# Two-layer decoder: self-attention, retention, cross-attention and two mixture-of-experts feed-forwards

A Trainium2 kernel in Tile, and a series of changes to it. Each change is traced through the code, then its result is given.

The kernel keeps the residual stream of 2,048 tokens in SBUF as 16 tiles `xs[i]` of `[128, 256]`, and every sublayer adds its result into them. Layer 0 runs self-attention, cross-attention and a capacity-limited expert layer; layer 1 runs chunked retention, cross-attention and an expert layer made of 23 blocks of 256 slots. Work is written as generators that `together` advances one step per round, so that several chunks or groups overlap, while Tile derives the semaphores from the tiles that each instruction reads and writes. The router picks two experts per token, `slot_lists` turns the choices into row indices by one-hot matmuls, and indirect DMAs from GpSimd gather token rows and scatter the weighted expert outputs into the DRAM tiles `made0` and `made1`. `add_results` reads both output rows of each token back and adds them to `xs[i]`, and the last loop stores `xs[i]` into `out`.

## The inputs

The reference program's inputs, by name, type and shape:

~~~text
x: float32 [2, 1024, 256]
ctx_1024: float32 [2, 64, 256]
mask_1x1xSxS2_bk0: bool [1, 1, 1024, 64]
mask_Bx1x1xS2_bf1: bool [2, 1, 1, 64]
L0_attn_Wq: float32 [256, 256]
L0_attn_Wk: float32 [256, 256]
L0_attn_Wv: float32 [256, 256]
L0_attn_Wo: float32 [256, 256]
L0_attn_quadrant_weights: float32 [4]
L0_xattn_Wq: float32 [256, 256]
L0_xattn_bq: float32 [256]
L0_xattn_Wk: float32 [256, 256]
L0_xattn_bk: float32 [256]
L0_xattn_Wv: float32 [256, 256]
L0_xattn_bv: float32 [256]
L0_xattn_Wo: float32 [256, 256]
L0_xattn_bo: float32 [256]
L0_ffn_router_weight: float32 [8, 256]
L0_ffn_ff_pre_act_weight: float32 [8, 1024, 256]
L0_ffn_gate_weight: float32 [8, 1024, 256]
L0_ffn_ff_post_act_weight: float32 [8, 256, 1024]
L1_attn_WQ: float32 [16, 16, 256]
L1_attn_WK: float32 [16, 16, 256]
L1_attn_WV: float32 [16, 16, 256]
L1_attn_WO: float32 [256, 256]
L1_attn_gamma: float32 [256]
L1_attn_beta: float32 [256]
L1_xattn_Wq: float32 [256, 256]
L1_xattn_bq: float32 [256]
L1_xattn_Wk: float32 [256, 256]
L1_xattn_bk: float32 [256]
L1_xattn_Wv: float32 [256, 256]
L1_xattn_bv: float32 [256]
L1_xattn_Wo: float32 [256, 256]
L1_xattn_bo: float32 [256]
L1_ffn_gate_w: float32 [256, 8]
L1_ffn_gate_b: float32 [8]
L1_ffn_w1: float32 [8, 256, 1024]
L1_ffn_b1: float32 [8, 1024]
L1_ffn_w2: float32 [8, 1024, 256]
L1_ffn_b2: float32 [8, 256]
~~~

## The kernel

This version passes the check below. Parts that the changes do not touch are left out, as marked.

~~~python
from contextlib import ExitStack
import numpy as np
import concourse.bass as bass
import concourse.tile as tile
from concourse import mybir
from concourse._compat import with_exitstack
F32 = mybir.dt.float32
BF16 = mybir.dt.bfloat16
FR = mybir.dt.float32r
I32 = mybir.dt.int32
U8 = mybir.dt.uint8
AF = mybir.ActivationFunctionType
ALU = mybir.AluOpType
AX = mybir.AxisListType
PSUM = bass.MemoryType.PSUM
DRAM = bass.MemoryType.DRAM
P = 128
B, S, D = 2, 1024, 256
H, DH = 16, 16
S2 = 64
NT = B * S // P
TB = S // P
KD = D // P
E, FF = 8, 1024
NF = FF // P
CAP = 640
CT = CAP // P
FC = E * CAP
BLK = 256
NB = 23
EPS_LN = 1e-5
EPS_W = 1.1920929e-07
def _columns(*widths):
    at, n = {}, 0
    for name, w in widths:
        at[name] = (n, n + w)
        n += w
    return at, n
_PACK, NPACK = _columns(
    ("ident", 128), ("idx", 8), ("rev", 8), ("hi", 128), ("blk8", 8), ("half", 2),
    ("iota", 128), ("pid", 1), ("who", 32),
)
_DECAY, NDECAY = _columns(("bmd", 256), ("dec", 2), ("odd", 2))
def constants():
    p = np.arange(P)
    packed = np.zeros((P, NPACK), np.float32)
    decay = np.zeros((P, NDECAY), np.float32)
    def put(name, a):
        c, at = (packed, _PACK) if name in _PACK else (decay, _DECAY)
        lo, hi = at[name]
        c[:, lo:hi] = np.asarray(a).reshape(P, hi - lo)
    put("ident", np.eye(P))
    gamma = 1.0 - 2.0 ** (-5.0 - np.arange(H, dtype=np.float64))
    row = gamma[np.arange(2)[None, :] * 8 + p[:, None] // DH]
    put("dec", row**P)
    same = (p[:, None] // DH) == (p[None, :] // DH)
    put("bmd", same[:, None, :] * (row**P)[:, :, None])
    put("odd", np.stack([p // DH % 2 == 0, p // DH % 2 == 1], 1))
    put("idx", np.broadcast_to(np.arange(8), (P, 8)))
    put("rev", np.broadcast_to(8 - np.arange(8), (P, 8)))
    put("hi", p[None, :] > p[:, None])
    put("iota", np.broadcast_to(p, (P, P)))
    put("pid", p)
    r_, i_ = np.arange(2)[:, None], np.arange(NT)[None, :]
    put("who", 1 + r_ * B * S + i_ * P + p[:, None, None])
    put("blk8", (p[:, None] // 16) == np.arange(8)[None, :])
    put("half", (p[:, None] // 64) == np.arange(2)[None, :])
    angle = (np.float32(10.0) ** (np.float32(-4.0) * (np.arange(0, DH, 2, dtype=np.float32) / np.float32(DH)))).astype(np.float32)
    na = (np.arange(S, dtype=np.float32)[:, None] * angle[None, :]).astype(np.float64)
    cs, sn = np.cos(na), np.sin(na)
    grow = gamma[None, :] ** p[:, None]
    decay2 = np.stack([grow, 1.0 / grow], 1)
    def turned(t):
        t = t.reshape(TB, P, 1, 1, DH) * decay2[None, :, :, :, None]
        return t.reshape(TB, P, 2 * D)
    turn = np.stack([turned(np.repeat(cs, 2, 1)), turned(np.stack([-sn, sn], -1).reshape(S, DH))], 2)
    turn = turn.reshape(TB * P, 4 * D).astype(np.float32)
    digits = np.array([d << (27 - 3 * n) for n in range(10) for d in range(8)], np.int32)
    return packed, decay, turn, np.ascontiguousarray(np.broadcast_to(digits, (P, 80)))
@with_exitstack
def decoder(ctx: ExitStack, tc: tile.TileContext, a: dict, out: bass.AP):
    nc = tc.nc
    V, A, G, T = nc.vector, nc.scalar, nc.gpsimd, nc.tensor
    cp = ctx.enter_context(tc.tile_pool(name="cp", bufs=1))
    wts = ctx.enter_context(tc.tile_pool(name="wts", bufs=1))
    nrm = ctx.enter_context(tc.tile_pool(name="nrm", bufs=4))
    dr = ctx.enter_context(tc.tile_pool(name="dr", bufs=1, space=DRAM))
    banks = {}
    def psum(name):
        return banks["pool"].tile([P, 512], F32, tag="sm", name=name)
    xall = cp.tile([P, NT, D], F32, name="xall")
    xs = [xall[:, i, :] for i in range(NT)]
    pack = cp.tile([P, NPACK], F32, tag="pack", name="pack")
    nc.scalar.dma_start(pack, a["pack"])
    def load_x(i, n):
        nc.sync.dma_start(
            xall[:, i : i + n, :], a["x"][i * P : (i + n) * P, :].rearrange("(t p) d -> p t d", p=P)
        )
    def const(name):
        lo, hi = _PACK[name]
        return pack[:, lo:hi]
    ident = const("ident")
    def weight(name, tag, pool=None):
        tag = tag if pool else {"wq": "w0", "wk": "w1", "wv": "w0", "wo": "w1"}[tag]
        w = (pool or wts).tile([P, KD, D], F32, tag=tag, name=name, bufs=8 if pool else None)
        nc.sync.dma_start(w, a[name].rearrange("(k p) n -> p k n", p=P))
        return w
    def column(name, n=KD):
        w = cp.tile([P, n], F32, tag=name, name=name)
        nc.scalar.dma_start(w, a[name])
        return w
    def spread(name, n):
        w = cp.tile([P, n], F32, tag=name, name=name)
        nc.scalar.dma_start(w, a[name].partition_broadcast(P))
        return w
    mhalf = cp.tile([P, H], F32, tag="mhalf", name="mhalf")
    G.memset(mhalf, -0.5)
    def layernorm(i, pool, tag, name):
        st = nrm.tile([P, 6], F32, tag="st", name=f"st_{name}")
        V.bn_stats(st, xs[i])
        mv = nrm.tile([P, 2], F32, tag="mv", name=f"mv_{name}")
        V.bn_aggr(mv, st)
        rs = nrm.tile([P, 1], F32, tag="rs", name=f"rs_{name}")
        G.tensor_scalar_add(rs, mv[:, 1:2], EPS_LN)
        G.tensor_tensor(rs, rs, mhalf[:, 0:1], ALU.pow)
        xn = pool.tile([P, D], F32, tag=tag, name=f"xn_{name}")
        V.tensor_scalar(xn, xs[i], mv[:, 0:1], rs, ALU.subtract, ALU.mult)
        return xn
    def normalised(tiles, pool, tag, name):
        n = len(tiles)
        mv = nrm.tile([P, n, 2], F32, tag="mv", name=f"mv_{name}")
        for j, i in enumerate(tiles):
            st = nrm.tile([P, 6], F32, tag="st", name=f"st_{name}_{i}")
            V.bn_stats(st, xs[i])
            V.bn_aggr(mv[:, j, :], st)
        rs = nrm.tile([P, n], F32, tag="rs", name=f"rs_{name}")
        G.tensor_scalar_add(rs, mv[:, :, 1], EPS_LN)
        G.tensor_tensor(rs, rs, mhalf[:, 0:n], ALU.pow)
        for j, i in enumerate(tiles):
            xn = pool.tile([P, D], F32, tag=tag, name=f"xn_{name}_{i}", bufs=2 if tag == "xc" else 3)
            V.tensor_scalar(xn, xs[i], mv[:, j, 0:1], rs[:, j : j + 1], ALU.subtract, ALU.mult)
            yield i, xn
    def split(pool, tag, src, name, bufs=None, rounder=None, taker=None):
        shape = list(src.shape)
        hi = pool.tile(shape, FR, tag=f"{tag}h", name=f"{name}h", bufs=bufs)
        lo = pool.tile(shape, FR, tag=f"{tag}l", name=f"{name}l", bufs=bufs)
        (rounder or A.copy)(hi, src)
        (taker or V).tensor_tensor(lo, src, hi.bitcast(F32), ALU.subtract)
        return hi, lo
    def halved(b, name, xtp):
        hi = xtp.tile([P, KD, S], FR, tag="xh", name=f"xh_{name}_{b}", bufs=1)
        lo = xtp.tile([P, KD, S], FR, tag="xl", name=f"xl_{name}_{b}", bufs=1)
# ... lines 153 to 163 left out
    def product(out_, l, r, n=KD):
        todo = [(u, v, k) for u, v in ((1, 0), (0, 1), (0, 0)) for k in range(n)]
        for i, (u, v, k) in enumerate(todo):
            T.matmul(out_, l(u, k), r(v, k), start=i == 0, stop=i == len(todo) - 1)
    def attention():
        with ExitStack() as st:
            big = st.enter_context(tc.tile_pool(name="big", bufs=3, space=PSUM))
            acc = st.enter_context(tc.tile_pool(name="acc", bufs=1, space=PSUM))
            sm = st.enter_context(tc.tile_pool(name="sm", bufs=4, space=PSUM))
            banks["pool"] = sm
            sp = st.enter_context(tc.tile_pool(name="at1", bufs=1))
            s2 = st.enter_context(tc.tile_pool(name="at2", bufs=2))
# ... lines 176 to 180 left out
            id16 = sp.tile([P, P], BF16, name="id16")
            V.tensor_copy(id16, ident)
            def mixed_keys():
                qm = sp.tile([P, 1], F32, name="qm")
                V.tensor_reduce(qm, qw, AX.X, ALU.max, negate=True)
                qe = sp.tile([P, 4], F32, name="qe")
                A.activation(qe, qw, AF.Exp, bias=qm)
                qs_ = sp.tile([P, 1], F32, name="qs")
# ... lines 189 to 191 left out
                wkm = sp.tile([P, KD, D], F32, name="wkm")
# ... lines 193 to 195 left out
                for r in range(2):
                    mix = s2.tile([P, KD * H, hh], F32, name=f"mix{r}", tag="mix")
# ... lines 198 to 203 left out
            NS = 6 * DH
            stacks = []
            for r in range(3):
                q = [sp.tile([NS + 3, 4, 512], BF16, name=f"qstack{r}_{n}") for n in range(2)]
                k = sp.tile([NS + 3, 4, S], BF16, name=f"kstack{r}")
# ... lines 209 to 212 left out
            def project(b, m, side):
                w, order = ((wq, (0, 0, 0, 1, 1, 2)), (wk, (0, 1, 2, 0, 1, 0)))[side]
                pc = s2.tile([P, 3, S], BF16, tag=f"pc{side}", bufs=2, name=f"pc{side}_{b}_{m}")
                for n in range(2):
# ... lines 217 to 222 left out
                    r1 = s2.tile([P, 512], F32, tag="r1", name=f"r1_{b}_{m}_{side}_{n}")
# ... lines 224 to 232 left out
                away = dr.tile([3, P, S], BF16, name=f"away{side}_{b}_{m}")
# ... lines 234 to 247 left out
            def values(b):
                vg = []
                for g in range(4):
                    v = s2.tile([P, TB, 4, 32], F32, tag="vg", name=f"vg{b}_{g}", bufs=5)
# ... lines 252 to 267 left out
            def maxima(u, i):
                t, n, j = i // 8, i // 4 % 2, i % 4
                if i % 32 == 0:
                    shifts[u] = s2.tile([P, 4, 4, 2], F32, tag="mx", name=f"mx{u}_{t}")
# ... lines 272 to 280 left out
            def shift(u, n):
                neg = s2.tile([P, 16], F32, tag="neg", name=f"neg{u}_{n}")
# ... lines 283 to 285 left out
                parts = s2.tile([P, 3, 16], BF16, tag="np", name=f"np{u}_{n}")
# ... lines 287 to 290 left out
                ps = sm.tile([48, P], BF16, tag="sm", name=f"psh{u}_{n}")
                T.transpose(ps, parts.rearrange("p r x -> p (r x)"), id16)
                sh = s2.tile([48, P], BF16, tag="sh", name=f"sh{u}_{n}")
                A.copy(sh, ps)
                away = dr.tile([3, 4, 512], BF16, name=f"shift{u}_{n}")
# ... lines 296 to 299 left out
            def ahead(n):
                for _ in range(min(n, len(queue))):
                    maxima(*queue.pop(0))
            post, prep = [], []
            def step():
                for work in (post, prep):
                    while work:
                        if next(work[0], work) is not work:
                            break
                        work.pop(0)
            def weigh(u, n, o, kt, es):
# ... lines 311 to 316 left out
                if kt == TB - 1:
                    osb = s2.tile([P, 512], F32, tag="osb", name=f"osb{u}_{n}")
                    A.copy(osb, o)
                    post.append(normalise(u, n, osb))
            def normalise(u, n, osb):
                b, g = units[u]
                if g == 0 and n == 0:
                    on[b] = s2.tile([P, TB, H, DH], F32, tag="on", name=f"on{b}", bufs=1)
# ... lines 325 to 327 left out
                rd = s2.tile([P, 4, 4], F32, tag="rd", name=f"rd{u}_{n}")
# ... lines 329 to 350 left out
            def attend(u, n):
                b, g = units[u]
                qs, ks = stacks[u % 3]
                o = acc.tile([P, 512], F32, tag="acc", name=f"o{u}_{n}")
                for kt in range(TB):
                    es = []
                    for j in range(4):
                        sc = big.tile([P, 512], F32, tag="big", name=f"sc{u}_{kt}_{j}_{n}")
# ... lines 359 to 361 left out
                        e = s2.tile([P, 512], F32, tag="es", name=f"es{u}_{kt}_{j}_{n}", bufs=8)
# ... lines 363 to 371 left out
            def finished(g):
                try:
                    while True:
                        next(g)
                except StopIteration as end:
                    return end.value
            def all_of(*gens):
                for g in gens:
                    for _ in g:
                        pass
# ... lines 382 to 393 left out
            def second_row():
                xT[1] = yield from halved(1, "at", sp)
                for m in range(2):
                    for side in range(2):
                        yield from project(1, m, side)
                        yield
# ... lines 400 to 408 left out
    def cross(st, pre, mask_of):
        sp = st.enter_context(tc.tile_pool(name=f"{pre}1", bufs=1))
        s2 = st.enter_context(tc.tile_pool(name=f"{pre}2", bufs=2))
# ... lines 412 to 421 left out
        kT = sp.tile([P, KD, P], F32, name=f"{pre}kT")
# ... lines 423 to 431 left out
        for b in range(B):
            kk = s2.tile([P, 2, 8, S2], F32, tag="at", name=f"{pre}kk{b}", bufs=4)
# ... lines 434 to 445 left out
            vs = s2.tile([P, D], F32, tag="vs", name=f"{pre}vs{b}")
            V.tensor_tensor(vs, ps[:, 0:D], bv, ALU.add)
            vv = sp.tile([P, 8, 2, DH], F32, name=f"{pre}vb{b}")
# ... lines 449 to 453 left out
        def group(b, n, after):
            tiles = [b * TB + 2 * n + tt for tt in range(2)]
            name = f"{pre}{b}_{n}"
            xh = s2.tile([P, KD, 2 * P], FR, tag="xh", name=f"xh{name}", bufs=1)
            xl = s2.tile([P, KD, 2 * P], FR, tag="xl", name=f"xl{name}", bufs=1)
# ... lines 459 to 469 left out
            qT = s2.tile([P, 2, 2 * P], F32, tag="qT", name=f"qT{name}", bufs=1)
# ... lines 471 to 480 left out
            for tt in range(2):
                tok = slice(tt * P, (tt + 1) * P)
                nm = f"{name}_{tt}"
                at = s2.tile([P, H, S2], F32, tag="at", name=f"at{nm}", bufs=4)
                mx = s2.tile([P, H], F32, tag="mx", name=f"mx{nm}")
# ... lines 486 to 498 left out
                sm_ = s2.tile([P, H], F32, tag="sum", name=f"sum{nm}")
# ... lines 500 to 505 left out
            aT = s2.tile([P, 8, 2 * P], F32, tag="aT", name=f"aT{name}", bufs=1)
# ... lines 507 to 515 left out
            oT = s2.tile([P, 2, 2 * P], F32, tag="oT", name=f"oT{name}", bufs=1)
# ... lines 517 to 536 left out
    def mask0(pool):
        raw = pool.tile([P, TB, S2], U8, name="mask0r")
        nc.scalar.dma_start(raw, a["mask0"].rearrange("(t p) s -> p t s", p=P))
        off = pool.tile([P, TB, S2], U8, name="mask0o")
        V.tensor_scalar(off, raw, 0.0, None, ALU.is_equal)
        low = pool.tile([P, 1], F32, name="mask0l")
        V.memset(low, -1000.0)
        def masked(sc, qp, kb, m, tok, b, t):
            product(sc, lambda r, _: qp[r][:, m, tok], lambda r, _: kb[r][:, m, :], 1)
            V.copy_predicated(
                sc.rearrange("p (h s) -> p h s", s=S2), off[:, t].unsqueeze(1).to_broadcast([P, 8, S2]),
                low.unsqueeze(2).to_broadcast([P, 8, S2]),
            )
        return masked
    def mask1(pool):
        raw = pool.tile([1, B, S2], U8, name="mask1r")
        nc.scalar.dma_start(raw, a["mask1"].rearrange("(o b s) -> o b s", o=1, b=B))
        mk = pool.tile([1, B, S2], F32, name="mask1m")
        V.tensor_copy(mk, raw)
        row = pool.tile([1, B, 8, S2], FR, name="mask1n")
        for h in range(8):
            V.tensor_scalar(row[:, :, h], mk, -1.0, 2.0**100, ALU.add, ALU.mult)
        one = pool.tile([1, P], FR, name="mask1one")
        V.tensor_copy(one, const("who")[0:1, 0:1].to_broadcast([1, P]))
        def masked(sc, qp, kb, m, tok, b, t):
            T.matmul(sc, one, row[:, b].rearrange("p h s -> p (h s)"), start=True, stop=False)
            for u, v in ((1, 0), (0, 1), (0, 0)):
                T.matmul(sc, qp[u][:, m, tok], kb[v][:, m, :], start=False, stop=(u, v) == (0, 0))
        return masked
    def together(rounds):
        rounds, running = iter(rounds), []
        while True:
            new = next(rounds, None)
            if new is None and not running:
                return
            running = [r for r in running if next(r, running) is not running]
            for r in new or ():
                if next(r, running) is not running:
                    running.append(r)
    def bc8(m):
        return m.unsqueeze(2).to_broadcast([P, NT, E])
    def e8(name):
        lo, hi = _PACK[name]
        return pack[:, lo:hi].unsqueeze(1).to_broadcast([P, NT, E])
    def router(pool, pre, rw):
        lg = pool.tile([P, NT, E], F32, name=f"{pre}lg")
        rows = dr.tile([B * S, D], F32, name=f"{pre}rows")
        def score(tiles):
            xns = list(normalised(tiles, nrm, "xr", f"{pre}{tiles[0]}"))
            for i, xn in xns:
                nc.sync.dma_start(rows[i * P : (i + 1) * P, :], xn)
            yield
            xTs = []
            for i, xn in xns:
                ps = psum(f"{pre}pl{i}")
                for k in range(KD):
                    T.transpose(ps[:, k * P : (k + 1) * P], xn[:, k * P : (k + 1) * P], ident)
                xT = nrm.tile([P, KD, P], F32, tag="xT", name=f"{pre}xT{i}", bufs=2)
                A.copy(xT, ps[:, 0:D].rearrange("p (k n) -> p k n", k=KD))
                xTs.append(xT)
            yield
            for (i, _), xT in zip(xns, xTs):
                ps = psum(f"{pre}lg{i}")[:, 0:E]
                for k in range(KD):
                    T.matmul(ps, xT[:, k, :], rw[:, k, :], start=k == 0, stop=k == KD - 1)
                A.copy(lg[:, i, :], ps)
        return score, lg, rows
    def top2(pool, lg, name):
        def small(tag, n=E):
            return pool.tile([P, NT, n] if n > 1 else [P, NT], F32, name=f"{name}{tag}")
        m = small("m", 1)
        V.reduce_max(m, lg, AX.X)
        pr = small("p")
        V.tensor_tensor(pr, lg, bc8(m), ALU.subtract)
        A.activation(pr, pr, AF.Exp)
        s = small("s", 1)
        V.reduce_sum(s, pr, AX.X)
        V.reciprocal(s, s)
        V.tensor_tensor(pr, pr, bc8(s), ALU.mult)
        hots = []
        ws = pool.tile([P, 2, NT], F32, name=f"{name}w")
        for r in range(2):
            V.reduce_max(ws[:, r], pr, AX.X)
            hot = small(f"h{r}")
            V.tensor_tensor(hot, pr, bc8(ws[:, r]), ALU.is_equal)
            V.tensor_tensor(hot, hot, e8("rev"), ALU.mult)
            f = small(f"f{r}", 1)
            V.reduce_max(f, hot, AX.X)
            V.tensor_tensor(hot, hot, bc8(f), ALU.is_equal)
            if r == 0:
                rest = small("rest")
                V.scalar_tensor_tensor(rest, hot, -2.0, pr, ALU.mult, ALU.add)
                pr = rest
            hots.append(hot)
        over_sum(pool, ws, f"{name}o")
        return hots, ws
    def over_sum(pool, ws, name):
        tot = pool.tile([P, NT], F32, name=f"{name}tot")
        V.tensor_tensor(tot, ws[:, 0], ws[:, 1], ALU.add)
        V.tensor_scalar(tot, tot, EPS_W, None, ALU.max)
        V.reciprocal(tot, tot)
        V.tensor_tensor(ws, ws, tot.unsqueeze(1).to_broadcast([P, 2, NT]), ALU.mult)
    def before(pool, m, name):
# ... lines 640 to 643 left out
        c = [pool.tile([P, NT, E], F32, name=f"{name}c{n}") for n in range(2)]
# ... lines 645 to 655 left out
    def chosen(pool, hots, table, name):
        out_ = pool.tile([P, 2, NT], F32, name=name)
        for r in range(2):
            t = pool.tile([P, NT, E], F32, name=f"{name}t{r}")
            V.tensor_tensor(t, hots[r], table, ALU.mult)
            V.reduce_sum(out_[:, r], t, AX.X)
        return out_
    def slot_lists(pool, keep, slot, ws, groups, name):
        si = pool.tile([P, 2 * NT], I32, name=f"{name}si")
        V.tensor_copy(si, slot.rearrange("p r i -> p (r i)"))
        at = pool.tile([P, 2, 2 * NT], I32, name=f"{name}at")
        V.tensor_scalar(at[:, 0], si, 7, None, ALU.logical_shift_right)
        V.tensor_scalar(at[:, 1], si, 127, None, ALU.bitwise_and)
        af = pool.tile([P, 2, 2 * NT], F32, name=f"{name}af")
        V.tensor_copy(af, at)
        shape = [P, 2 * NT, groups]
        col = pool.tile(shape, F32, name=f"{name}col")
# ... lines 673 to 676 left out
        vals = pool.tile([P, 2 * NT, 2, groups], F32, name=f"{name}vals")
# ... lines 678 to 682 left out
        for n in range(2 * NT):
            row = pool.tile([P, P], F32, tag=f"{name}row", name=f"{name}row{n}", bufs=8)
            V.tensor_scalar(row, const("iota"), af[:, 1, n : n + 1], None, ALU.is_equal)
            T.matmul(
                ps, row, vals[:, n].rearrange("p v g -> p (v g)"), start=n == 0, stop=n == 2 * NT - 1
            )
        w = keep.tile([P, groups], F32, name=f"{name}w")
        A.copy(w, ps[:, groups : 2 * groups])
        who = pool.tile([P, groups], F32, name=f"{name}who")
        V.tensor_scalar(who, ps[:, 0:groups], -1.0, 0.0, ALU.add, ALU.max)
        none = pool.tile([P, groups], F32, name=f"{name}none")
        V.tensor_scalar(none, ps[:, 0:groups], 0.0, float(4 * B * S), ALU.is_equal, ALU.mult)
        tok = keep.tile([P, groups], I32, name=f"{name}tok")
        V.tensor_copy(tok, who)
        V.tensor_scalar(tok, tok, B * S - 1, None, ALU.bitwise_and)
        dst = keep.tile([P, groups], I32, name=f"{name}dst")
        V.tensor_tensor(dst, who, none, ALU.add)
        return tok, dst, w
    def gathered(pool, rows, tok, groups, name, bufs=2):
        n = len(groups)
        hi = pool.tile([P, KD, n * P], FR, tag="xh", name=f"xh{name}", bufs=bufs)
        lo = pool.tile([P, KD, n * P], FR, tag="xl", name=f"xl{name}", bufs=bufs)
        for j, g in enumerate(groups):
            xe = pool.tile([P, D], F32, tag="xe", name=f"xe{name}_{j}", bufs=6)
            G.indirect_dma_start(
                out=xe, out_offset=None, in_=rows,
                in_offset=bass.IndirectOffsetOnAxis(ap=tok[:, g : g + 1], axis=0),
            )
            ps = psum(f"pxe{name}_{j}")[:, 0:D].rearrange("p (k n) -> p k n", k=KD)
            for k in range(KD):
                T.transpose(ps[:, k, :], xe[:, k * P : (k + 1) * P], ident)
            cols = slice(j * P, (j + 1) * P)
            A.copy(hi[:, :, cols], ps)
            V.tensor_tensor(lo[:, :, cols], ps, hi[:, :, cols].bitcast(F32), ALU.subtract)
        return hi, lo
    def results(pool, made, ps, w, dst, g, name):
        ye = pool.tile([P, D], F32, tag="ye", name=f"ye{name}", bufs=4)
        A.activation(ye, ps, AF.Copy, scale=w[:, g : g + 1])
        G.indirect_dma_start(
            out=made, out_offset=bass.IndirectOffsetOnAxis(ap=dst[:, g : g + 1], axis=0),
            in_=ye, in_offset=None, bounds_check=2 * B * S - 1, oob_is_err=False,
        )
    def add_results(pool, made, i):
        y = pool.tile([P, 2, D], F32, tag="yy", name=f"yy{i}", bufs=2)
        nc.sync.dma_start(
            y, made.rearrange("(r t) d -> t r d", r=2)[i * P : (i + 1) * P]
        )
        V.tensor_tensor(xs[i], xs[i], y[:, 0], ALU.add)
        V.tensor_tensor(xs[i], xs[i], y[:, 1], ALU.add)
    made0 = dr.tile([2 * B * S, D], F32, name="made0")
    def clear_made():
        with tc.tile_pool(name="clr", bufs=1) as pool:
            zero = pool.tile([P, 4 * D], F32, name="zero")
            G.memset(zero, 0.0)
            z = made0.rearrange("(p n) d -> p (n d)", p=P)
            for n in range(2 * NT // 4):
                nc.sync.dma_start(z[:, n * 4 * D : (n + 1) * 4 * D], zero)
    def capacity_lists(rp, keep_pool, lg):
        hots, ws = top2(rp, lg, "mo")
        we = rp.tile([P, NT, E], F32, name="we")
        tmp = rp.tile([P, NT, E], F32, name="wtmp")
# ... lines 744 to 748 left out
        digits = rp.tile([P, 10, 8], I32, name="digits")
        nc.sync.dma_start(digits, a["digits"].rearrange("p (n d) -> p n d", d=8))
        found = [rp.tile([P, 8, E], F32, name=f"found{n}") for n in range(2)]
        V.memset(found[0][:, 0], 0.0)
        r2 = rp
        for n in range(10):
            f, g = found[n % 2], found[(n + 1) % 2]
            cand = rp.tile([P, 7, E], I32, tag="cand", name=f"cand{n}", bufs=2)
# ... lines 757 to 761 left out
            for h in range(2):
                half = slice(h * NT // 2, (h + 1) * NT // 2)
                ge = rp.tile([P, NT // 2, 7, E], BF16, tag="ge", name=f"ge{n}_{h}", bufs=2)
# ... lines 765 to 780 left out
        keep = rp.tile([P, NT, E], BF16, name="keep")
        V.tensor_tensor(keep, we, least, ALU.is_gt)
        same = rp.tile([P, NT, E], BF16, name="same")
# ... lines 784 to 787 left out
        left = rp.tile([P, E], F32, name="left")
# ... lines 789 to 793 left out
        row = rp.tile([P, NT, E], F32, name="row")
# ... lines 795 to 803 left out
    def expert_weights(e, which):
        out_ = []
        for name, tag, axis in which:
            src = a[name][e].rearrange("(k p) n -> p k n", p=P)
            halves = []
            for h in range(2):
                part = src[:, :, h * 512 : (h + 1) * 512] if axis else src[:, 4 * h : 4 * h + 4, :]
                w = ffw.tile([P, part.shape[1], part.shape[2]], F32, tag="raw", name=f"{name}{e}_{h}", bufs=4)
# ... lines 812 to 815 left out
    def capacity_experts(rows, tok, dst, w):
        s2 = ffw
        NH = CAP // 2
        for e in range(E):
# ... lines 820 to 823 left out
            hh = s2.tile([P, NF, CAP], FR, tag="hh", name=f"hh{e}", bufs=1)
            hl = s2.tile([P, NF, CAP], FR, tag="hl", name=f"hl{e}", bufs=1)
            for f in range(NF):
                h, fo = divmod(f, 4)
                for n in range(2):
# ... lines 829 to 835 left out
                    sg = s2.tile([P, NH], F32, tag="sg", name=f"sg{e}_{f}_{n}", bufs=3)
                    A.activation(sg, ps[0][:, 0:NH], AF.Silu)
                    V.tensor_tensor(sg, ps[1][:, 0:NH], sg, ALU.mult)
                    A.copy(hh[:, f, cols], sg)
                    V.tensor_tensor(hl[:, f, cols], sg, hh[:, f, cols].bitcast(F32), ALU.subtract)
            for c in range(CT):
                ps = psum(f"pye{e}_{c}")
                product(
                    ps[:, 0:D], lambda r, f: (hh, hl)[r][:, f, c * P : (c + 1) * P],
                    lambda r, f: wo[f // 4][r][:, f % 4, :], NF,
                )
                results(s2, made0, ps[:, 0:D], w, dst, e * CT + c, f"m{e}_{c}")
    def rsqrt(pool, va, n, name):
        y = pool.tile([P, n], F32, tag="rsy", name=f"rsy{name}")
        yi = y.bitcast(I32)
        V.tensor_scalar(yi, va.bitcast(I32), 1, None, ALU.logical_shift_right)
        V.tensor_scalar(yi, yi, -1.0, float(0x5F3759DF), ALU.mult, ALU.add)
        t = pool.tile([P, n], F32, tag="rst", name=f"rst{name}")
        for _ in range(4):
            V.tensor_tensor(t, y, y, ALU.mult)
            V.scalar_tensor_tensor(t, t, -0.5, va, ALU.mult, ALU.mult)
            V.scalar_tensor_tensor(y, t, 1.5, y, ALU.add, ALU.mult)
        return y
    def retention(st, ready):
        if True:
            sp = st.enter_context(tc.tile_pool(name="re1", bufs=1))
            s2 = st.enter_context(tc.tile_pool(name="re2", bufs=2))
            wqk = [sp.tile([P, KD, 2 * D], FR, name=f"wqk{r}") for r in range(2)]
            for n, (name, tag) in enumerate((("L1_attn_WQ", "wq"), ("L1_attn_WK", "wk"))):
                w = weight(name, tag)
                at = slice(n * D, (n + 1) * D)
# ... lines 867 to 873 left out
            for k in range(KD):
                bk = sp.tile([P, P], F32, tag="betk", name=f"betk{k}", bufs=2)
                V.tensor_copy(bk, bet[:, k : k + 1].to_broadcast([P, P]))
                T.matmul(ps[:, 0:D], bk, wo_[:, k, :], start=k == 0, stop=k == KD - 1)
            offset = sp.tile([P, D], F32, name="r_offset")
# ... lines 879 to 883 left out
            tables = sp.tile([P, NDECAY], F32, name="tables")
            nc.scalar.dma_start(tables, a["decay"])
            def const(name):
                lo, hi = _DECAY[name]
                return tables[:, lo:hi]
            bmd = const("bmd").rearrange("p (m n) -> p m n", m=2)
            pairs_ = []
            for n in range(4):
                m = sp.tile([P, 8, 2, 32], F32, name=f"veo{n}")
                G.memset(m, 0.0)
                pairs_.append(m)
            states = [sp.tile([P, 2, P], F32, name=f"state{b}") for b in range(B)]
            parts, count = {}, [0]
            def prepare(tiles):
                for i in tiles:
                    ready(i)
# ... lines 900 to 905 left out
            def chunk(b, c, turn):
# ... lines 907 to 909 left out
                S_ = states[b]
# ... lines 911 to 914 left out
                vs = s2.tile([P, D], F32, tag="vs", name=f"vs{name}")
# ... lines 916 to 922 left out
                ra = s2.tile([P, 2 * D], F32, tag="ra", name=f"ra{name}")
                rb = s2.tile([P, 2 * H, DH // 2, 2], F32, tag="rb", name=f"rb{name}", bufs=1)
# ... lines 925 to 935 left out
                kT = s2.tile([P, 2, P], F32, tag="kT", name=f"kT{name}")
                A.copy(kT, pt[:, 1])
                qe = s2.tile([P, 2, 2, P], F32, tag="qe", name=f"qe{name}")
                for r in range(2):
                    A.activation(qe[:, :, r, :], pt[:, 0], AF.Copy, scale=const("odd")[:, r : r + 1])
                if c > 0:
                    qT = s2.tile([P, 2, P], F32, tag="qT", name=f"qT{name}")
                    V.tensor_copy(qT, pt[:, 0])
                    Sm = s2.tile([P, 2, P], F32, tag="Sm", name=f"Sm{name}")
                    G.tensor_tensor(Sm, S_, bmd, ALU.mult)
                if c < TB - 1:
# ... lines 947 to 954 left out
                    else:
                        for m in range(2):
                            V.scalar_tensor_tensor(
                                S_[:, m], S_[:, m], const("dec")[:, m : m + 1], pst[:, m], ALU.mult, ALU.add
                            )
                yield
                sds = []
                for hf in range(2):
                    sd = s2.tile([P, 2, 2, 2, P], F32, tag="sd", name=f"sd{name}_{hf}", bufs=3)
                    scs = [psum(f"sc{name}_{hf}_{qq}").rearrange("p (m n) -> p m n", m=2) for qq in range(2)]
                    for m in range(2):
                        for qq, sc in enumerate(scs):
                            q = 2 * hf + qq
                            T.matmul(
                                sc[:, m, :], kT[32 * q : 32 * q + 32, m, :],
                                qe[32 * q : 32 * q + 32, m].rearrange("p r n -> p (r n)"), start=True, stop=True,
                            )
                    for qq, sc in enumerate(scs):
                        A.copy(sd[:, qq].rearrange("p m r n -> p m (r n)"), sc)
                    s8 = sd.rearrange("p q m r n -> p (q m r) n")
                    G.affine_select(
                        s8, s8, pattern=[[0, 8], [1, P]], base=0, channel_multiplier=-1,
                        compare_op=ALU.is_ge, fill=0.0,
                    )
                    sds.append(sd)
                yield
                ro = psum(f"ro{name}")[:, 0:D].rearrange("p (m n) -> p m n", m=2)
                for m in range(2):
                    if c > 0:
                        T.matmul(ro[:, m, :], Sm[:, m, :], qT[:, m, :], start=m == 0, stop=False)
                for m in range(2):
                    for r in range(2):
                        for q in range(4):
                            T.matmul(
                                ro[32 * q : 32 * q + 32, m, :], veo[:, 4 * m + q, r, :], sds[q // 2][:, q % 2, m, r, :],
                                start=c == 0 and m == 0 and r == 0, stop=m == 1 and r == 1,
                            )
                rT = s2.tile([P, 2, P], F32, tag="rT", name=f"rT{name}")
                A.copy(rT, ro)
                yield
                pn = psum(f"pn{name}")[:, 0:D]
                for m in range(2):
                    T.transpose(pn[:, m * P : (m + 1) * P], rT[:, m, :], ident)
                p3 = pn.rearrange("p (h c) -> p h c", c=DH)
                mu = s2.tile([P, H], F32, tag="mu", name=f"mu{name}")
                V.reduce_sum(mu, p3, AX.X)
                V.tensor_scalar(mu, mu, 1.0 / DH, None, ALU.mult)
                rn = s2.tile([P, H, DH], F32, tag="rn", name=f"rn{name}")
                V.tensor_tensor(rn, p3, mu.unsqueeze(2).to_broadcast([P, H, DH]), ALU.subtract)
                sq = s2.tile([P, H, DH], F32, tag="sq", name=f"sq{name}")
                A.activation(sq, rn, AF.Square)
                va = s2.tile([P, H], F32, tag="va", name=f"va{name}")
# ... lines 1007 to 1010 left out
                yield
# ... lines 1012 to 1017 left out
                py = psum(f"py{name}")[:, 0:D]
                product(py, lambda r, k: rp[r][:, k, :], lambda r, k: wo[r][:, k, :])
                V.tensor_tensor(xs[i], xs[i], py, ALU.add)
            def steps():
                for c0 in range(0, TB, 2):
                    for b in range(B):
                        prepare([b * TB + c0 + n for n in range(2)])
                    for c in range(c0, c0 + 2):
                        turn = s2.tile([P, 4 * D], F32, tag="turn", name=f"turn{c}")
                        nc.sync.dma_start(turn, a["turn"][c * P : (c + 1) * P, :])
                        for b in range(B):
                            yield chunk(b, c, turn)
            return steps()
    made1 = dr.tile([2 * B * S, D], F32, name="made1")
    def block_lists(rp, keep_pool, lg):
        gb = spread("L1_ffn_gate_b", E)
        b2 = rp.tile([E, D], F32, name="b2")
        nc.sync.dma_start(b2, a["L1_ffn_b2"])
        V.tensor_tensor(lg, lg, gb.unsqueeze(1).to_broadcast([P, NT, E]), ALU.add)
        hots, ws = top2(rp, lg, "de")
        took = rp.tile([P, NT, E], BF16, name="took")
        V.tensor_tensor(took, hots[0], hots[1], ALU.add)
        pos, total = before(rp, took, "took")
        n = rp.tile([P, E], I32, name="nblk")
        V.tensor_scalar(n, total, float(BLK - 1), None, ALU.add)
        V.tensor_scalar(n, n, 8, None, ALU.logical_shift_right)
        upto = [rp.tile([P, E], F32, name=f"upto{r}") for r in range(2)]
        V.tensor_copy(upto[0], n)
        for r, d in enumerate((1, 2, 4)):
            u, v = upto[r % 2], upto[(r + 1) % 2]
            V.tensor_copy(v[:, 0:d], u[:, 0:d])
            V.tensor_tensor(v[:, d:], u[:, d:], u[:, : E - d], ALU.add)
        start = rp.tile([P, E], F32, name="start")
        V.memset(start[:, 0:1], 0.0)
        V.tensor_scalar(start[:, 1:], upto[1][:, : E - 1], float(BLK), None, ALU.mult)
        V.tensor_tensor(pos, pos, start.unsqueeze(1).to_broadcast([P, NT, E]), ALU.add)
        slot = chosen(rp, hots, pos, "dslot")
        le = rp.tile([P, NB, E], F32, name="le")
        V.tensor_tensor(
            le, upto[1].unsqueeze(1).to_broadcast([P, NB, E]),
            const("iota")[:, 0:NB].unsqueeze(2).to_broadcast([P, NB, E]), ALU.is_le,
        )
        ex = rp.tile([P, NB], F32, name="ex")
        V.reduce_sum(ex, le, AX.X)
        V.tensor_scalar(ex, ex, float(E - 1), float(P), ALU.min, ALU.mult)
        wrow = keep_pool.tile([P, NB], I32, name="wrow")
        V.tensor_scalar(wrow, ex, const("pid"), None, ALU.add)
        cw = rp.tile([P, NT, E], F32, name="cw")
        tmp = rp.tile([P, NT, E], F32, name="ctmp")
        V.tensor_tensor(cw, hots[0], bc8(ws[:, 0]), ALU.mult)
        V.tensor_tensor(tmp, hots[1], bc8(ws[:, 1]), ALU.mult)
        V.tensor_tensor(cw, cw, tmp, ALU.add)
        lists = slot_lists(rp, keep_pool, slot, ws, 2 * NB, "de")
        for i in range(0, NT, 4):
            ps = psum(f"pcw{i}")
            for j in range(4):
                T.transpose(ps[0:E, j * P : (j + 1) * P], cw[:, i + j, :], ident)
            ct = rp.tile([E, 512], F32, tag="ct", name=f"ct{i}", bufs=2)
            A.copy(ct, ps[0:E, :])
            for j in range(4):
                pb = psum(f"pb{i}_{j}")
                T.matmul(pb[:, 0:D], ct[:, j * P : (j + 1) * P], b2, start=True, stop=True)
                V.tensor_tensor(xs[i + j], xs[i + j], pb[:, 0:D], ALU.add)
        return lists, wrow
    def block_experts(rows, lists, wrow):
        tok, dst, w = lists
        raws, w1s, w2s, xqs, hps = {}, {}, {}, {}, {}
        def fetch(q):
            pair = []
            for n, cols in ((1, 2 * FF + NF), (2, 2 * FF)):
                raw = ffw.tile([P, cols], F32, tag=f"raw{n}", name=f"raw{n}_{q}", bufs=2)
                G.indirect_dma_start(
                    out=raw, out_offset=None, in_=a[f"L1_ffn_w{n}"],
                    in_offset=bass.IndirectOffsetOnAxis(ap=wrow[:, q : q + 1], axis=0),
                )
                pair.append(raw)
            raws[q] = pair
        def both(tag, shape, q):
            return [ffw.tile(shape, FR, tag=f"{tag}{r}", name=f"{tag}{r}_{q}", bufs=2) for r in range(2)]
        def halve(two, src, at, copy):
            copy(two[0][at], src[at])
            V.tensor_tensor(two[1][at], src[at], two[0][at].bitcast(F32), ALU.subtract)
        def halve1(q, f):
            if f == 0:
                w1s[q] = both("w1", [P, KD, FF], q)
            src = raws[q][0][:, 0 : 2 * FF].rearrange("p (k n) -> p k n", k=KD)
            halve(w1s[q], src, (slice(None), slice(None), slice(f * P, (f + 2) * P)), A.copy)
        def halve2(q, f):
            if f == 0:
                w2s[q] = both("w2", [P, NF, D], q)
            src = raws[q][1].rearrange("p (k n) -> p k n", k=NF)
            halve(w2s[q], src, (slice(None), slice(f, f + 2)), V.tensor_copy)
        def second(q, c):
            ps = psum(f"pdy{q}_{c}")
            product(
                ps[:, 0:D], lambda r, f: hps[q][r][:, f, c * P : (c + 1) * P], lambda r, f: w2s[q][r][:, f, :], NF
            )
            results(ffw, made1, ps[:, 0:D], w, dst, 2 * q + c, f"d{q}_{c}")
        def ready(q):
            xqs[q] = gathered(ffw, rows, tok, (2 * q, 2 * q + 1), f"d{q}")
        fetch(0)
        ready(0)
# ... lines 1120 to 1122 left out
        for q in range(NB):
# ... lines 1124 to 1128 left out
            for f in range(0, NF, 2):
                ps = psum(f"pdh{q}_{f}").rearrange("p (j n) -> p j n", j=2)
                hs = ffw.tile([P, 2, BLK], F32, tag="hs", name=f"hs{q}_{f}", bufs=3)
# ... lines 1132 to 1149 left out
    def small_weight(name):
        w = cp.tile([P, KD, E], F32, name=f"w{name}")
        nc.sync.dma_start(w, a[name].rearrange("(k p) e -> p k e", p=P))
        return w
    attention()
    ctxT = cp.tile([P, KD, P], F32, tag="ctxT", name="ctxT")
    nc.scalar.dma_start(ctxT, a["ctxT"].rearrange("(k p) n -> p k n", p=P))
    ctx2 = cp.tile([P, KD, B, 2, S2], F32, tag="ctx2", name="ctx2")
    for r in range(2):
        G.tensor_copy(ctx2[:, :, :, r, :], ctxT.rearrange("p k (b s) -> p k b s", b=B))
    ones16 = cp.tile([P, P], BF16, name="ones16")
    G.memset(ones16, 1.0)
    hi16 = cp.tile([P, P], BF16, name="hi16")
    G.tensor_copy(hi16, const("hi"))
    clear_made()
    banks["pool"] = ctx.enter_context(tc.tile_pool(name="banks", bufs=8, space=PSUM))
    with tc.tile_pool(name="lists0", bufs=1) as lp:
        score, lg, rows = router(lp, "mo", small_weight("L0_ffn_router"))
        with ExitStack() as st:
            group = cross(st, "L0_xattn", mask0)
            together([group(b, n, score)] for b in range(B) for n in range(TB // 2))
        with tc.tile_pool(name="rt0", bufs=1) as rp:
            lists = capacity_lists(rp, lp, lg)
        with tc.tile_pool(name="ffw0", bufs=2) as ffw:
            capacity_experts(rows, *lists)
    with tc.tile_pool(name="lists1", bufs=1) as lp:
        score, lg, rows = router(lp, "de", small_weight("L1_ffn_gate_w"))
        with ExitStack() as st:
            chunks = retention(st, lambda i: add_results(lp, made0, i))
            group = cross(st, "L1_xattn", mask1)
            def pieces():
                for r in range(2 * TB + 7):
                    new = [next(chunks)] if r < 2 * TB else []
                    q, b = divmod(r - 7, 4)
                    if q >= 0 and b < 2:
                        new.append(group(b, q, score))
                    yield new
            together(pieces())
        with tc.tile_pool(name="rt1", bufs=1) as rp:
            lists, wrow = block_lists(rp, lp, lg)
        with tc.tile_pool(name="ffw1", bufs=2) as ffw:
            block_experts(rows, lists, wrow)
            for i in range(NT):
                add_results(ffw, made1, i)
                nc.sync.dma_start(out[i * P : (i + 1) * P, :], xs[i])
def layout(inputs):
    n = {k: np.asarray(v) for k, v in inputs.items()}
    def cols(v):
        return v.reshape(-1, P).T
    arrays = {
        "x": n["x"].reshape(B * S, D),
        "ctxT": n["ctx_1024"].reshape(B * S2, D).T,
        "mask0": n["mask_1x1xSxS2_bk0"].reshape(S, S2),
        "mask1": n["mask_Bx1x1xS2_bf1"].reshape(B * S2),
        "quad": n["L0_attn_quadrant_weights"],
        "L0_ffn_router": n["L0_ffn_router_weight"].T,
        "L0_ffn_pre": n["L0_ffn_ff_pre_act_weight"].transpose(0, 2, 1),
        "L0_ffn_gate": n["L0_ffn_gate_weight"].transpose(0, 2, 1),
        "L0_ffn_post": n["L0_ffn_ff_post_act_weight"].transpose(0, 2, 1),
        "L1_attn_WO": n["L1_attn_WO"],
        "L1_attn_gamma": cols(n["L1_attn_gamma"]),
        "L1_attn_beta": cols(n["L1_attn_beta"]),
        "L1_ffn_w1": np.concatenate(
            (
                n["L1_ffn_w1"].reshape(E, KD, P, FF).transpose(0, 2, 1, 3).reshape(E * P, 2 * FF),
                n["L1_ffn_b1"].reshape(E, NF, P).transpose(0, 2, 1).reshape(E * P, NF),
            ),
            axis=1,
        ),
        "L1_ffn_w2": n["L1_ffn_w2"].reshape(E, NF, P, D).transpose(0, 2, 1, 3).reshape(E * P, 2 * FF),
    }
    arrays["pack"], arrays["decay"], arrays["turn"], arrays["digits"] = constants()
    for w in ("Wq", "Wk", "Wv", "Wo"):
        arrays[f"L0_attn_{w}"] = n[f"L0_attn_{w}"]
        arrays[f"L0_xattn_{w}"] = n[f"L0_xattn_{w}"].T
        arrays[f"L1_xattn_{w}"] = n[f"L1_xattn_{w}"]
    for w in ("WQ", "WK", "WV"):
        arrays[f"L1_attn_{w}"] = n[f"L1_attn_{w}"].reshape(D, D).T
    for pre in ("L0_xattn", "L1_xattn"):
        for w in ("bq", "bk"):
            arrays[f"{pre}_{w}"] = cols(n[f"{pre}_{w}"])
        for w in ("bv", "bo"):
            arrays[f"{pre}_{w}"] = n[f"{pre}_{w}"]
    for w in ("gate_w", "gate_b", "b2"):
        arrays[f"L1_ffn_{w}"] = n[f"L1_ffn_{w}"]
    return {k: np.ascontiguousarray(v) for k, v in arrays.items()}
def kernel(**inputs):
    import concourse.bacc as bacc
    from concourse.bass_utils import run_bass_kernel_spmd
    arrays = layout(inputs)
    nc = bacc.Bacc("TRN2", target_bir_lowering=False, num_devices=1)
    args = {
        k: nc.dram_tensor(f"in_{k}", v.shape, mybir.dt.from_np(v.dtype), kind="ExternalInput").ap()
        for k, v in arrays.items()
    }
    out = nc.dram_tensor("out_x", (B * S, D), F32, kind="ExternalOutput").ap()
# ... lines 1246 to 1248 left out
    return r.results[0]["out_x"].reshape(B, S, D)
~~~

## The check

Each version is built for the chip and then run in the instruction-level simulator with its race detector on. The run must end, and the outputs must be finite and agree with the reference within bounds. A version can fail by a data race (a PSUM bank conflict among them), a semaphore race, a deadlock, NaN or inf, wrong values, a read of memory that it has not written, or a refusal by the build. The simulator fills memory that was never written with NaN and refuses most reads of bytes that still belong to an earlier tile. Tile gives a tile its slot at its first write; tiles of one tag take their slots in the order in which the code first writes them, while other ready work may be reordered; a deadlock over slots is found when the kernel is built.

## Change 1, to the kernel above

This one passes the check and is taken as given; some later changes start from it.

~~~diff
--- before.py
+++ after.py
@@ -1242,8 +1242,8 @@
         k: nc.dram_tensor(f"in_{k}", v.shape, mybir.dt.from_np(v.dtype), kind="ExternalInput").ap()
         for k, v in arrays.items()
     }
-    out = nc.dram_tensor("out_x", (B * S, D), F32, kind="ExternalOutput").ap()
+    out = nc.dram_tensor("out_x", ((NT + 1) * P, D), F32, kind="ExternalOutput").ap()
     with tile.TileContext(nc) as tc:
         decoder(tc, args, out)
     r = run_bass_kernel_spmd(nc, [{f"in_{k}": v for k, v in arrays.items()}], core_ids=[0])
-    return r.results[0]["out_x"].reshape(B, S, D)
+    return r.results[0]["out_x"][: B * S].reshape(B, S, D)
~~~

## Change 2, to the kernel above

~~~diff
--- before.py
+++ after.py
@@ -959,19 +959,18 @@
                             )
                 yield
                 sds = []
-                for hf in range(2):
-                    sd = s2.tile([P, 2, 2, 2, P], F32, tag="sd", name=f"sd{name}_{hf}", bufs=3)
-                    scs = [psum(f"sc{name}_{hf}_{qq}").rearrange("p (m n) -> p m n", m=2) for qq in range(2)]
-                    for m in range(2):
-                        for qq, sc in enumerate(scs):
+                for m in range(2):
+                    sd = s2.tile([P, 4, 2, P], F32, tag="sd", name=f"sd{name}_{m}", bufs=3)
+                    for hf in range(2):
+                        sc = psum(f"sc{name}_{m}_{hf}").rearrange("p (q n) -> p q n", q=2)
+                        for qq in range(2):
                             q = 2 * hf + qq
                             T.matmul(
-                                sc[:, m, :], kT[32 * q : 32 * q + 32, m, :],
+                                sc[:, qq, :], kT[32 * q : 32 * q + 32, m, :],
                                 qe[32 * q : 32 * q + 32, m].rearrange("p r n -> p (r n)"), start=True, stop=True,
                             )
-                    for qq, sc in enumerate(scs):
-                        A.copy(sd[:, qq].rearrange("p m r n -> p m (r n)"), sc)
-                    s8 = sd.rearrange("p q m r n -> p (q m r) n")
+                        A.copy(sd[:, 2 * hf : 2 * hf + 2].rearrange("p q r n -> p q (r n)"), sc)
+                    s8 = sd.rearrange("p q r n -> p (q r) n")
                     G.affine_select(
                         s8, s8, pattern=[[0, 8], [1, P]], base=0, channel_multiplier=-1,
                         compare_op=ALU.is_ge, fill=0.0,
@@ -986,7 +985,7 @@
                     for r in range(2):
                         for q in range(4):
                             T.matmul(
-                                ro[32 * q : 32 * q + 32, m, :], veo[:, 4 * m + q, r, :], sds[q // 2][:, q % 2, m, r, :],
+                                ro[32 * q : 32 * q + 32, m, :], veo[:, 4 * m + q, r, :], sds[m][:, q, r, :],
                                 start=c == 0 and m == 0 and r == 0, stop=m == 1 and r == 1,
                             )
                 rT = s2.tile([P, 2, P], F32, tag="rT", name=f"rT{name}")
~~~

The change groups the retention scores in `sd` by `m` instead of by `hf`, so each `sc` bank holds two values of `q` for one `m`. Two things are to be checked: whether matmuls reading different 32-partition row groups never write one `sc` bank at the same time, and whether `sds[m][:, q, r, :]` holds the masked scores that `veo[:, 4 * m + q, r, :]` must meet.

`psum` returns a `[P, 512]` fp32 tile, 2 KiB per partition and so one bank. With `m` = 0 and `hf` = 0, two neighbouring matmuls fill one `sc`: `sc[:, 0, :]` from `kT[0:32]` and `sc[:, 1, :]` from `kT[32:64]`, each 256 columns on all 128 partitions. The Trainium skill's page "TensorE: Matmul & The Clock Gate" takes the row tile from the operand's start partition and lets different row tiles run concurrently, about 4 ns apart. Its page "PSUM — Partial Sum Buffer" forbids two row tiles to write one bank and quadrant together, and the hardware does not arbitrate. The outputs share no byte and both instructions sit on TensorE, so only queue order stands between them, and that is no wait. The first `chunk` already holds two unordered writes to one bank.

The copy into `sd[:, 2 * hf : 2 * hf + 2]` puts each `q` at index `q`, with `r` as halves of 128 columns. `affine_select` masks all eight blocks alike. `sds[m][:, q, r, :]` therefore matches `veo[:, 4 * m + q, r, :]`. The layout is right, and the bank collision remains.

Verdict: it fails with a data race.

Result: the version failed with a data race.

~~~text
PsumBankConflict: PSUM bank conflict (core 0): PE WRITE(scre0_0_0_0_12308) and the earlier PE WRITE(scre0_0_0_0_12308) both use PSUM bank 3, partitions 0-31, and nothing orders them: the earlier instruction is PE instruction #6609 and engine PE is only synchronized with PE instructions through #6594. PSUM collision: two Tensor Engine matmuls from different row tiles (stationary operands at SBUF partitions 0 and 32, tiling mode 32x128) write the same PSUM bank quadrant (partitions 0-127 and 0-127) without ordering. The PE array runs different row tiles of one tiling mode concurrently; on trn2 this is NRT error 1004 (PSUM_COLLISION) at 4 or more fp32 columns per matmul and silently wrong sums at 1-2 columns. Order the two with a semaphore wait, or put them on different banks. (neuron-cc's scheduler fences such pairs, in a pass concourse does not run; Tile serializes the accesses to each PSUM bank.)
[cut]
~~~

## Change 3, on top of change 1

~~~diff
--- before.py
+++ after.py
@@ -38,7 +38,7 @@
     return at, n
 _PACK, NPACK = _columns(
     ("ident", 128), ("idx", 8), ("rev", 8), ("hi", 128), ("blk8", 8), ("half", 2),
-    ("iota", 128), ("pid", 1), ("who", 32),
+    ("iota", 128), ("pid", 1), ("spare", 1), ("who", 32),
 )
 _DECAY, NDECAY = _columns(("bmd", 256), ("dec", 2), ("odd", 2))
 def constants():
@@ -61,8 +61,8 @@
     put("hi", p[None, :] > p[:, None])
     put("iota", np.broadcast_to(p, (P, P)))
     put("pid", p)
-    r_, i_ = np.arange(2)[:, None], np.arange(NT)[None, :]
-    put("who", 1 + r_ * B * S + i_ * P + p[:, None, None])
+    put("spare", B * S + p)
+    put("who", np.broadcast_to(1 + np.arange(NT) * P + p[:, None, None], (P, 2, NT)))
     put("blk8", (p[:, None] // 16) == np.arange(8)[None, :])
     put("half", (p[:, None] // 64) == np.arange(2)[None, :])
     angle = (np.float32(10.0) ** (np.float32(-4.0) * (np.arange(0, DH, 2, dtype=np.float32) / np.float32(DH)))).astype(np.float32)
@@ -691,10 +691,9 @@
         who = pool.tile([P, groups], F32, name=f"{name}who")
         V.tensor_scalar(who, ps[:, 0:groups], -1.0, 0.0, ALU.add, ALU.max)
         none = pool.tile([P, groups], F32, name=f"{name}none")
-        V.tensor_scalar(none, ps[:, 0:groups], 0.0, float(4 * B * S), ALU.is_equal, ALU.mult)
+        V.tensor_scalar(none, ps[:, 0:groups], 0.0, const("spare"), ALU.is_equal, ALU.mult)
         tok = keep.tile([P, groups], I32, name=f"{name}tok")
         V.tensor_copy(tok, who)
-        V.tensor_scalar(tok, tok, B * S - 1, None, ALU.bitwise_and)
         dst = keep.tile([P, groups], I32, name=f"{name}dst")
         V.tensor_tensor(dst, who, none, ALU.add)
         return tok, dst, w
@@ -715,28 +714,24 @@
             A.copy(hi[:, :, cols], ps)
             V.tensor_tensor(lo[:, :, cols], ps, hi[:, :, cols].bitcast(F32), ALU.subtract)
         return hi, lo
-    def results(pool, made, ps, w, dst, g, name):
+    def results(pool, sums, ps, w, dst, g, name):
         ye = pool.tile([P, D], F32, tag="ye", name=f"ye{name}", bufs=4)
         A.activation(ye, ps, AF.Copy, scale=w[:, g : g + 1])
         G.indirect_dma_start(
-            out=made, out_offset=bass.IndirectOffsetOnAxis(ap=dst[:, g : g + 1], axis=0),
-            in_=ye, in_offset=None, bounds_check=2 * B * S - 1, oob_is_err=False,
+            out=sums, out_offset=bass.IndirectOffsetOnAxis(ap=dst[:, g : g + 1], axis=0),
+            in_=ye, in_offset=None, compute_op=ALU.add,
         )
-    def add_results(pool, made, i):
-        y = pool.tile([P, 2, D], F32, tag="yy", name=f"yy{i}", bufs=2)
-        nc.sync.dma_start(
-            y, made.rearrange("(r t) d -> t r d", r=2)[i * P : (i + 1) * P]
-        )
-        V.tensor_tensor(xs[i], xs[i], y[:, 0], ALU.add)
-        V.tensor_tensor(xs[i], xs[i], y[:, 1], ALU.add)
-    made0 = dr.tile([2 * B * S, D], F32, name="made0")
-    def clear_made():
+    def stored(i, sums):
+        nc.sync.dma_start(sums[i * P : (i + 1) * P, :], xs[i])
+    sums0 = dr.tile([(NT + 1) * P, D], F32, name="sums0")
+    def clear_spare():
         with tc.tile_pool(name="clr", bufs=1) as pool:
-            zero = pool.tile([P, 4 * D], F32, name="zero")
+            zero = pool.tile([P, D], F32, name="zero")
             G.memset(zero, 0.0)
-            z = made0.rearrange("(p n) d -> p (n d)", p=P)
-            for n in range(2 * NT // 4):
-                nc.sync.dma_start(z[:, n * 4 * D : (n + 1) * 4 * D], zero)
+            for sums in (sums0, out):
+                nc.sync.dma_start(sums[NT * P :, :], zero)
+    def reloaded(i):
+        nc.sync.dma_start(xs[i], sums0[i * P : (i + 1) * P, :])
     def capacity_lists(rp, keep_pool, lg):
         hots, ws = top2(rp, lg, "mo")
         we = rp.tile([P, NT, E], F32, name="we")
@@ -844,7 +839,7 @@
                     ps[:, 0:D], lambda r, f: (hh, hl)[r][:, f, c * P : (c + 1) * P],
                     lambda r, f: wo[f // 4][r][:, f % 4, :], NF,
                 )
-                results(s2, made0, ps[:, 0:D], w, dst, e * CT + c, f"m{e}_{c}")
+                results(s2, sums0, ps[:, 0:D], w, dst, e * CT + c, f"m{e}_{c}")
     def rsqrt(pool, va, n, name):
         y = pool.tile([P, n], F32, tag="rsy", name=f"rsy{name}")
         yi = y.bitcast(I32)
@@ -1028,7 +1023,6 @@
                         for b in range(B):
                             yield chunk(b, c, turn)
             return steps()
-    made1 = dr.tile([2 * B * S, D], F32, name="made1")
     def block_lists(rp, keep_pool, lg):
         gb = spread("L1_ffn_gate_b", E)
         b2 = rp.tile([E, D], F32, name="b2")
@@ -1078,6 +1072,7 @@
                 pb = psum(f"pb{i}_{j}")
                 T.matmul(pb[:, 0:D], ct[:, j * P : (j + 1) * P], b2, start=True, stop=True)
                 V.tensor_tensor(xs[i + j], xs[i + j], pb[:, 0:D], ALU.add)
+                stored(i + j, out)
         return lists, wrow
     def block_experts(rows, lists, wrow):
         tok, dst, w = lists
@@ -1112,7 +1107,7 @@
             product(
                 ps[:, 0:D], lambda r, f: hps[q][r][:, f, c * P : (c + 1) * P], lambda r, f: w2s[q][r][:, f, :], NF
             )
-            results(ffw, made1, ps[:, 0:D], w, dst, 2 * q + c, f"d{q}_{c}")
+            results(ffw, out, ps[:, 0:D], w, dst, 2 * q + c, f"d{q}_{c}")
         def ready(q):
             xqs[q] = gathered(ffw, rows, tok, (2 * q, 2 * q + 1), f"d{q}")
         fetch(0)
@@ -1161,7 +1156,7 @@
     G.memset(ones16, 1.0)
     hi16 = cp.tile([P, P], BF16, name="hi16")
     G.tensor_copy(hi16, const("hi"))
-    clear_made()
+    clear_spare()
     banks["pool"] = ctx.enter_context(tc.tile_pool(name="banks", bufs=8, space=PSUM))
     with tc.tile_pool(name="lists0", bufs=1) as lp:
         score, lg, rows = router(lp, "mo", small_weight("L0_ffn_router"))
@@ -1175,7 +1170,7 @@
     with tc.tile_pool(name="lists1", bufs=1) as lp:
         score, lg, rows = router(lp, "de", small_weight("L1_ffn_gate_w"))
         with ExitStack() as st:
-            chunks = retention(st, lambda i: add_results(lp, made0, i))
+            chunks = retention(st, reloaded)
             group = cross(st, "L1_xattn", mask1)
             def pieces():
                 for r in range(2 * TB + 7):
@@ -1189,9 +1184,6 @@
             lists, wrow = block_lists(rp, lp, lg)
         with tc.tile_pool(name="ffw1", bufs=2) as ffw:
             block_experts(rows, lists, wrow)
-            for i in range(NT):
-                add_results(ffw, made1, i)
-                nc.sync.dma_start(out[i * P : (i + 1) * P, :], xs[i])
 def layout(inputs):
     n = {k: np.asarray(v) for k, v in inputs.items()}
     def cols(v):
~~~

The change replaces `made0` and `made1` with scatter-adds into `sums0` and `out`, sends empty slots to spare rows, stores `xs` into `out` in `block_lists`, and reloads `xs` from `sums0`. Two things are to be checked: whether each row index occurs at most once in the `dst` column of one scatter-add, and whether every token row of `sums0` holds its `xs` row before `results` adds to it.

Column `e * CT + c` of `dst` holds 128 slots of one expert in layer 0. In layer 1, `start` is a multiple of `BLK`, so column `2 * q + c` is half of a 256-slot block of one expert. `top2` lowers the first choice by 2 in `rest`, so a token's two experts differ and the token stands at most once in a column. An empty slot gets `who` 0 plus `none` = `B * S + p`, a different row in each partition. The indices of one scatter-add are distinct.

The names `sums0` and `stored` arrive with this diff, so the diff shows every use. `clear_spare` writes `sums[NT * P :, :]`, rows 2,048 to 2,175, and the one call of `stored` is `stored(i + j, out)`. Rows 0 to 2,047 of `sums0` receive no plain write and start as NaN.

By the Trainium skill's page "DMA: Bandwidth & Descriptors", an accumulate reads its destination. NaN plus `ye` is NaN, and rows that no slot names stay NaN. `reloaded` then reads 128 * 256 NaN out of `sums0` for a tile of `xs`; the layer-0 residual is lost.

Verdict: it produces NaN or inf.

Result: the version produced NaN or inf.

~~~text
NonfiniteError: sums0_71 has 32768 nan elements, 100%
~~~

## Change 4, on top of change 1

~~~diff
--- before.py
+++ after.py
@@ -38,7 +38,7 @@
     return at, n
 _PACK, NPACK = _columns(
     ("ident", 128), ("idx", 8), ("rev", 8), ("hi", 128), ("blk8", 8), ("half", 2),
-    ("iota", 128), ("pid", 1), ("who", 32),
+    ("iota", 128), ("pid", 1), ("spare", 1), ("who", 32),
 )
 _DECAY, NDECAY = _columns(("bmd", 256), ("dec", 2), ("odd", 2))
 def constants():
@@ -61,8 +61,8 @@
     put("hi", p[None, :] > p[:, None])
     put("iota", np.broadcast_to(p, (P, P)))
     put("pid", p)
-    r_, i_ = np.arange(2)[:, None], np.arange(NT)[None, :]
-    put("who", 1 + r_ * B * S + i_ * P + p[:, None, None])
+    put("spare", B * S + p)
+    put("who", np.broadcast_to(1 + np.arange(NT) * P + p[:, None, None], (P, 2, NT)))
     put("blk8", (p[:, None] // 16) == np.arange(8)[None, :])
     put("half", (p[:, None] // 64) == np.arange(2)[None, :])
     angle = (np.float32(10.0) ** (np.float32(-4.0) * (np.arange(0, DH, 2, dtype=np.float32) / np.float32(DH)))).astype(np.float32)
@@ -691,10 +691,9 @@
         who = pool.tile([P, groups], F32, name=f"{name}who")
         V.tensor_scalar(who, ps[:, 0:groups], -1.0, 0.0, ALU.add, ALU.max)
         none = pool.tile([P, groups], F32, name=f"{name}none")
-        V.tensor_scalar(none, ps[:, 0:groups], 0.0, float(4 * B * S), ALU.is_equal, ALU.mult)
+        V.tensor_scalar(none, ps[:, 0:groups], 0.0, const("spare"), ALU.is_equal, ALU.mult)
         tok = keep.tile([P, groups], I32, name=f"{name}tok")
         V.tensor_copy(tok, who)
-        V.tensor_scalar(tok, tok, B * S - 1, None, ALU.bitwise_and)
         dst = keep.tile([P, groups], I32, name=f"{name}dst")
         V.tensor_tensor(dst, who, none, ALU.add)
         return tok, dst, w
@@ -715,28 +714,24 @@
             A.copy(hi[:, :, cols], ps)
             V.tensor_tensor(lo[:, :, cols], ps, hi[:, :, cols].bitcast(F32), ALU.subtract)
         return hi, lo
-    def results(pool, made, ps, w, dst, g, name):
+    def results(pool, sums, ps, w, dst, g, name):
         ye = pool.tile([P, D], F32, tag="ye", name=f"ye{name}", bufs=4)
         A.activation(ye, ps, AF.Copy, scale=w[:, g : g + 1])
         G.indirect_dma_start(
-            out=made, out_offset=bass.IndirectOffsetOnAxis(ap=dst[:, g : g + 1], axis=0),
-            in_=ye, in_offset=None, bounds_check=2 * B * S - 1, oob_is_err=False,
+            out=sums, out_offset=bass.IndirectOffsetOnAxis(ap=dst[:, g : g + 1], axis=0),
+            in_=ye, in_offset=None, compute_op=ALU.add,
         )
-    def add_results(pool, made, i):
-        y = pool.tile([P, 2, D], F32, tag="yy", name=f"yy{i}", bufs=2)
-        nc.sync.dma_start(
-            y, made.rearrange("(r t) d -> t r d", r=2)[i * P : (i + 1) * P]
-        )
-        V.tensor_tensor(xs[i], xs[i], y[:, 0], ALU.add)
-        V.tensor_tensor(xs[i], xs[i], y[:, 1], ALU.add)
-    made0 = dr.tile([2 * B * S, D], F32, name="made0")
-    def clear_made():
+    def stored(i, sums):
+        nc.sync.dma_start(sums[i * P : (i + 1) * P, :], xs[i])
+    sums0 = dr.tile([(NT + 1) * P, D], F32, name="sums0")
+    def clear_spare():
         with tc.tile_pool(name="clr", bufs=1) as pool:
-            zero = pool.tile([P, 4 * D], F32, name="zero")
+            zero = pool.tile([P, D], F32, name="zero")
             G.memset(zero, 0.0)
-            z = made0.rearrange("(p n) d -> p (n d)", p=P)
-            for n in range(2 * NT // 4):
-                nc.sync.dma_start(z[:, n * 4 * D : (n + 1) * 4 * D], zero)
+            for sums in (sums0, out):
+                nc.sync.dma_start(sums[NT * P :, :], zero)
+    def reloaded(i):
+        nc.sync.dma_start(xs[i], sums0[i * P : (i + 1) * P, :])
     def capacity_lists(rp, keep_pool, lg):
         hots, ws = top2(rp, lg, "mo")
         we = rp.tile([P, NT, E], F32, name="we")
@@ -844,7 +839,7 @@
                     ps[:, 0:D], lambda r, f: (hh, hl)[r][:, f, c * P : (c + 1) * P],
                     lambda r, f: wo[f // 4][r][:, f % 4, :], NF,
                 )
-                results(s2, made0, ps[:, 0:D], w, dst, e * CT + c, f"m{e}_{c}")
+                results(s2, sums0, ps[:, 0:D], w, dst, e * CT + c, f"m{e}_{c}")
     def rsqrt(pool, va, n, name):
         y = pool.tile([P, n], F32, tag="rsy", name=f"rsy{name}")
         yi = y.bitcast(I32)
@@ -1112,7 +1107,7 @@
             product(
                 ps[:, 0:D], lambda r, f: hps[q][r][:, f, c * P : (c + 1) * P], lambda r, f: w2s[q][r][:, f, :], NF
             )
-            results(ffw, made1, ps[:, 0:D], w, dst, 2 * q + c, f"d{q}_{c}")
+            results(ffw, out, ps[:, 0:D], w, dst, 2 * q + c, f"d{q}_{c}")
         def ready(q):
             xqs[q] = gathered(ffw, rows, tok, (2 * q, 2 * q + 1), f"d{q}")
         fetch(0)
@@ -1161,13 +1156,17 @@
     G.memset(ones16, 1.0)
     hi16 = cp.tile([P, P], BF16, name="hi16")
     G.tensor_copy(hi16, const("hi"))
-    clear_made()
+    clear_spare()
     banks["pool"] = ctx.enter_context(tc.tile_pool(name="banks", bufs=8, space=PSUM))
     with tc.tile_pool(name="lists0", bufs=1) as lp:
         score, lg, rows = router(lp, "mo", small_weight("L0_ffn_router"))
+        def scored(tiles):
+            for i in tiles:
+                stored(i, sums0)
+            yield from score(tiles)
         with ExitStack() as st:
             group = cross(st, "L0_xattn", mask0)
-            together([group(b, n, score)] for b in range(B) for n in range(TB // 2))
+            together([group(b, n, scored)] for b in range(B) for n in range(TB // 2))
         with tc.tile_pool(name="rt0", bufs=1) as rp:
             lists = capacity_lists(rp, lp, lg)
         with tc.tile_pool(name="ffw0", bufs=2) as ffw:
@@ -1175,7 +1174,7 @@
     with tc.tile_pool(name="lists1", bufs=1) as lp:
         score, lg, rows = router(lp, "de", small_weight("L1_ffn_gate_w"))
         with ExitStack() as st:
-            chunks = retention(st, lambda i: add_results(lp, made0, i))
+            chunks = retention(st, reloaded)
             group = cross(st, "L1_xattn", mask1)
             def pieces():
                 for r in range(2 * TB + 7):
@@ -1189,9 +1188,6 @@
             lists, wrow = block_lists(rp, lp, lg)
         with tc.tile_pool(name="ffw1", bufs=2) as ffw:
             block_experts(rows, lists, wrow)
-            for i in range(NT):
-                add_results(ffw, made1, i)
-                nc.sync.dma_start(out[i * P : (i + 1) * P, :], xs[i])
 def layout(inputs):
     n = {k: np.asarray(v) for k, v in inputs.items()}
     def cols(v):
~~~

The change replaces `made0` and `made1` with scatter-adds into `sums0` and `out`, sends empty slots to spare rows, stores `xs` into `sums0` through `scored`, and reloads it with `reloaded`. Two things are to be checked: whether every token row of `out` holds its `xs` row before `results` adds to it, and whether `scored` stores each `xs[i]` after its last layer-0 cross-attention update.

`clear_spare` zeroes `out` from row `NT * P` on, which is rows 2,048 to 2,175. `results(ffw, out, ...)` then adds into `out` with `compute_op=ALU.add`. `block_lists` leaves its last sum in SBUF with `V.tensor_tensor(xs[i + j], xs[i + j], pb[:, 0:D], ALU.add)`, `scored` hands `stored` only `sums0`, and the diff deletes the loop with `nc.sync.dma_start(out[i * P : (i + 1) * P, :], xs[i])`. Rows 0 to 2,047 of `out` are still NaN when a scatter-add reads its destination, and NaN plus `ye` is NaN.

`group` receives `scored` where it received `score`. `scored` issues `stored(i, sums0)` for both tiles and enters `score` with no `yield` between; `score` runs `normalised` on the same `xs[i]` before its own first `yield`. The store reads each tile in the state that the router scores, and the eight groups name all 16 tiles once. `sums0` is complete, so this place holds.

`kernel` returns exactly the first `B * S` rows of `out`, so every returned row is NaN. On a chip the layer-1 residual would be missing from those rows too.

Verdict: it produces NaN or inf.

Result: the version produced NaN or inf.

~~~text
output 0 (2, 1024, 256): relative error nan (under 2e-2 is asked for); farthest at (0, 0, 0): nan for -3.26363205909729; 524288 of 524288 elements are not finite
~~~
